# Ordering of reuse of the product ring buffers on the vector engine in the fused embedding, CIN and top-MLP kernel, plus a build-time printout of SBUF space

A Trainium2 kernel in raw Bass, reviewed for correctness before it was run.

## The reference

~~~python
import numpy as np
import jax
import jax.numpy as jnp
def _softmax(x, axis=-1):
    return jax.nn.softmax(x, axis=axis)
def _gelu(x):
    return jax.nn.gelu(x, approximate=True)
def _silu(x):
    return jax.nn.silu(x)
def _sigmoid(x):
    return jax.nn.sigmoid(x)
def _layernorm(x, axis=-1, eps=1e-05):
    m = jnp.mean(x, axis=axis, keepdims=True)
    v = jnp.var(x, axis=axis, keepdims=True)
    return (x - m) / jnp.sqrt(v + eps)
def _scatter_add(tgt, idx, src, axis=0):
    return tgt.at[idx].add(src)
def _segment_sum(src, seg, n):
    return jax.ops.segment_sum(src, seg, n)
kernel_name = 'mk_dlrm_tower_d1_rec_r8_a5d795'
def setup_inputs(seed: int=0):
    np.random.seed(seed)
    _w = jnp.asarray
    def _rec_inputs():
        import jax
        import jax.numpy as jnp
        _tk = jax.random.key(seed)
        dense_ctx = jax.random.normal(jax.random.fold_in(_tk, 190), (1024, 16), jnp.float32)
        ids = jnp.stack([jax.random.randint(jax.random.fold_in(_tk, 200 + f), (1024,), 0, v, jnp.int32) for f, v in enumerate([12500, 125000, 1250, 125000, 1000, 12500, 1000, 125000, 1000, 12500, 1250, 1250, 1250, 1000, 12500, 1000, 1000, 12500, 1000, 1250, 1000, 1250, 1250, 1250, 1000, 1000, 1000, 1250, 12500, 1000, 1250, 1250])], axis=1)
        tbl_0 = 0.05 * jax.random.normal(jax.random.fold_in(_tk, 500 + 0), (12500, 64), jnp.float32)
        tbl_1 = 0.05 * jax.random.normal(jax.random.fold_in(_tk, 500 + 1), (125000, 64), jnp.float32)
        tbl_2 = 0.05 * jax.random.normal(jax.random.fold_in(_tk, 500 + 2), (1250, 64), jnp.float32)
        tbl_3 = 0.05 * jax.random.normal(jax.random.fold_in(_tk, 500 + 3), (125000, 64), jnp.float32)
        tbl_4 = 0.05 * jax.random.normal(jax.random.fold_in(_tk, 500 + 4), (1000, 64), jnp.float32)
        tbl_5 = 0.05 * jax.random.normal(jax.random.fold_in(_tk, 500 + 5), (12500, 64), jnp.float32)
        tbl_6 = 0.05 * jax.random.normal(jax.random.fold_in(_tk, 500 + 6), (1000, 64), jnp.float32)
        tbl_7 = 0.05 * jax.random.normal(jax.random.fold_in(_tk, 500 + 7), (125000, 64), jnp.float32)
        tbl_8 = 0.05 * jax.random.normal(jax.random.fold_in(_tk, 500 + 8), (1000, 64), jnp.float32)
        tbl_9 = 0.05 * jax.random.normal(jax.random.fold_in(_tk, 500 + 9), (12500, 64), jnp.float32)
        tbl_10 = 0.05 * jax.random.normal(jax.random.fold_in(_tk, 500 + 10), (1250, 64), jnp.float32)
        tbl_11 = 0.05 * jax.random.normal(jax.random.fold_in(_tk, 500 + 11), (1250, 64), jnp.float32)
        tbl_12 = 0.05 * jax.random.normal(jax.random.fold_in(_tk, 500 + 12), (1250, 64), jnp.float32)
        tbl_13 = 0.05 * jax.random.normal(jax.random.fold_in(_tk, 500 + 13), (1000, 64), jnp.float32)
        tbl_14 = 0.05 * jax.random.normal(jax.random.fold_in(_tk, 500 + 14), (12500, 64), jnp.float32)
        tbl_15 = 0.05 * jax.random.normal(jax.random.fold_in(_tk, 500 + 15), (1000, 64), jnp.float32)
        tbl_16 = 0.05 * jax.random.normal(jax.random.fold_in(_tk, 500 + 16), (1000, 64), jnp.float32)
        tbl_17 = 0.05 * jax.random.normal(jax.random.fold_in(_tk, 500 + 17), (12500, 64), jnp.float32)
        tbl_18 = 0.05 * jax.random.normal(jax.random.fold_in(_tk, 500 + 18), (1000, 64), jnp.float32)
        tbl_19 = 0.05 * jax.random.normal(jax.random.fold_in(_tk, 500 + 19), (1250, 64), jnp.float32)
        tbl_20 = 0.05 * jax.random.normal(jax.random.fold_in(_tk, 500 + 20), (1000, 64), jnp.float32)
        tbl_21 = 0.05 * jax.random.normal(jax.random.fold_in(_tk, 500 + 21), (1250, 64), jnp.float32)
        tbl_22 = 0.05 * jax.random.normal(jax.random.fold_in(_tk, 500 + 22), (1250, 64), jnp.float32)
        tbl_23 = 0.05 * jax.random.normal(jax.random.fold_in(_tk, 500 + 23), (1250, 64), jnp.float32)
        tbl_24 = 0.05 * jax.random.normal(jax.random.fold_in(_tk, 500 + 24), (1000, 64), jnp.float32)
        tbl_25 = 0.05 * jax.random.normal(jax.random.fold_in(_tk, 500 + 25), (1000, 64), jnp.float32)
        tbl_26 = 0.05 * jax.random.normal(jax.random.fold_in(_tk, 500 + 26), (1000, 64), jnp.float32)
        tbl_27 = 0.05 * jax.random.normal(jax.random.fold_in(_tk, 500 + 27), (1250, 64), jnp.float32)
        tbl_28 = 0.05 * jax.random.normal(jax.random.fold_in(_tk, 500 + 28), (12500, 64), jnp.float32)
        tbl_29 = 0.05 * jax.random.normal(jax.random.fold_in(_tk, 500 + 29), (1000, 64), jnp.float32)
        tbl_30 = 0.05 * jax.random.normal(jax.random.fold_in(_tk, 500 + 30), (1250, 64), jnp.float32)
        tbl_31 = 0.05 * jax.random.normal(jax.random.fold_in(_tk, 500 + 31), (1250, 64), jnp.float32)
        _rk = jax.random.fold_in(_tk, 7)
        W_top1 = 0.0693375 * jax.random.normal(jax.random.fold_in(_tk, 801), (208, 512), jnp.float32)
        W_top2 = 0.0441942 * jax.random.normal(jax.random.fold_in(_tk, 802), (512, 256), jnp.float32)
        W_top3 = 0.0625 * jax.random.normal(jax.random.fold_in(_tk, 803), (256, 1), jnp.float32)
        b_top1 = jnp.zeros((512,), jnp.float32)
        b_top2 = jnp.zeros((256,), jnp.float32)
        return (dense_ctx, ids, tbl_0, tbl_1, tbl_2, tbl_3, tbl_4, tbl_5, tbl_6, tbl_7, tbl_8, tbl_9, tbl_10, tbl_11, tbl_12, tbl_13, tbl_14, tbl_15, tbl_16, tbl_17, tbl_18, tbl_19, tbl_20, tbl_21, tbl_22, tbl_23, tbl_24, tbl_25, tbl_26, tbl_27, tbl_28, tbl_29, tbl_30, tbl_31, W_top1, b_top1, W_top2, b_top2, W_top3)
    dense_ctx, ids, tbl_0, tbl_1, tbl_2, tbl_3, tbl_4, tbl_5, tbl_6, tbl_7, tbl_8, tbl_9, tbl_10, tbl_11, tbl_12, tbl_13, tbl_14, tbl_15, tbl_16, tbl_17, tbl_18, tbl_19, tbl_20, tbl_21, tbl_22, tbl_23, tbl_24, tbl_25, tbl_26, tbl_27, tbl_28, tbl_29, tbl_30, tbl_31, W_top1, b_top1, W_top2, b_top2, W_top3 = _rec_inputs()
    def _L0_rec_setup():
        import jax, jax.numpy as jnp
        import numpy as np
        B, F, D = (256, 32, 64)
        LAYER_SIZE = (128, 128)
        def _cin_layer(h, x0, W, b):
            bsz, H, d = h.shape
            M = x0.shape[1]
            z = jnp.einsum('bhd,bmd->bhmd', h, x0).reshape(bsz, H * M, d)
            out = jnp.einsum('bcd,oc->bod', z, W) + b[None, :, None]
            return jax.nn.relu(out)
        key = jax.random.key(seed)
        k1, k2, k3 = jax.random.split(key, 3)
        inputs = jax.random.normal(k1, (B, F, D), dtype=jnp.float32)
        W0 = jax.random.normal(k2, (LAYER_SIZE[0], F * F), dtype=jnp.float32) * 0.03
        b0 = jnp.zeros((LAYER_SIZE[0],), dtype=jnp.float32)
        W1 = jax.random.normal(k3, (LAYER_SIZE[1], LAYER_SIZE[0] // 2 * F), dtype=jnp.float32) * 0.03
        b1 = jnp.zeros((LAYER_SIZE[1],), dtype=jnp.float32)
        return {'inputs': inputs, 'W0': W0, 'b0': b0, 'W1': W1, 'b1': b1}
    _L0_rec_all = _L0_rec_setup()
    _L0_rec_in = {k: v for k, v in _L0_rec_all.items() if k in ('W0', 'b0', 'W1', 'b1')}
    del _L0_rec_all
    return {'dense_ctx': dense_ctx, 'ids': ids, 'tbl_0': tbl_0, 'tbl_1': tbl_1, 'tbl_2': tbl_2, 'tbl_3': tbl_3, 'tbl_4': tbl_4, 'tbl_5': tbl_5, 'tbl_6': tbl_6, 'tbl_7': tbl_7, 'tbl_8': tbl_8, 'tbl_9': tbl_9, 'tbl_10': tbl_10, 'tbl_11': tbl_11, 'tbl_12': tbl_12, 'tbl_13': tbl_13, 'tbl_14': tbl_14, 'tbl_15': tbl_15, 'tbl_16': tbl_16, 'tbl_17': tbl_17, 'tbl_18': tbl_18, 'tbl_19': tbl_19, 'tbl_20': tbl_20, 'tbl_21': tbl_21, 'tbl_22': tbl_22, 'tbl_23': tbl_23, 'tbl_24': tbl_24, 'tbl_25': tbl_25, 'tbl_26': tbl_26, 'tbl_27': tbl_27, 'tbl_28': tbl_28, 'tbl_29': tbl_29, 'tbl_30': tbl_30, 'tbl_31': tbl_31, 'W_top1': W_top1, 'b_top1': b_top1, 'W_top2': W_top2, 'b_top2': b_top2, 'W_top3': W_top3, 'L0_rec_W0': _L0_rec_in['W0'], 'L0_rec_b0': _L0_rec_in['b0'], 'L0_rec_W1': _L0_rec_in['W1'], 'L0_rec_b1': _L0_rec_in['b1']}
def reference(dense_ctx, ids, tbl_0, tbl_1, tbl_2, tbl_3, tbl_4, tbl_5, tbl_6, tbl_7, tbl_8, tbl_9, tbl_10, tbl_11, tbl_12, tbl_13, tbl_14, tbl_15, tbl_16, tbl_17, tbl_18, tbl_19, tbl_20, tbl_21, tbl_22, tbl_23, tbl_24, tbl_25, tbl_26, tbl_27, tbl_28, tbl_29, tbl_30, tbl_31, W_top1, b_top1, W_top2, b_top2, W_top3, L0_rec_W0, L0_rec_b0, L0_rec_W1, L0_rec_b1):
    import jax
    import jax.numpy as jnp
    def _L0_rec_ref(inputs, W0, b0, W1, b1):
        import jax, jax.numpy as jnp
        import numpy as np
        B, F, D = (256, 32, 64)
        LAYER_SIZE = (128, 128)
        def _cin_layer(h, x0, W, b):
            bsz, H, d = h.shape
            M = x0.shape[1]
            z = jnp.einsum('bhd,bmd->bhmd', h, x0).reshape(bsz, H * M, d)
            out = jnp.einsum('bcd,oc->bod', z, W) + b[None, :, None]
            return jax.nn.relu(out)
        out0 = _cin_layer(inputs, inputs, W0, b0)
        half = LAYER_SIZE[0] // 2
        next_hidden = out0[:, :half, :]
        direct0 = out0[:, half:, :]
        direct1 = _cin_layer(next_hidden, inputs, W1, b1)
        result = jnp.concatenate([direct0, direct1], axis=1)
        return jnp.sum(result, axis=-1)
    e = jnp.stack([tbl_0[ids[:, 0]], tbl_1[ids[:, 1]], tbl_2[ids[:, 2]], tbl_3[ids[:, 3]], tbl_4[ids[:, 4]], tbl_5[ids[:, 5]], tbl_6[ids[:, 6]], tbl_7[ids[:, 7]], tbl_8[ids[:, 8]], tbl_9[ids[:, 9]], tbl_10[ids[:, 10]], tbl_11[ids[:, 11]], tbl_12[ids[:, 12]], tbl_13[ids[:, 13]], tbl_14[ids[:, 14]], tbl_15[ids[:, 15]], tbl_16[ids[:, 16]], tbl_17[ids[:, 17]], tbl_18[ids[:, 18]], tbl_19[ids[:, 19]], tbl_20[ids[:, 20]], tbl_21[ids[:, 21]], tbl_22[ids[:, 22]], tbl_23[ids[:, 23]], tbl_24[ids[:, 24]], tbl_25[ids[:, 25]], tbl_26[ids[:, 26]], tbl_27[ids[:, 27]], tbl_28[ids[:, 28]], tbl_29[ids[:, 29]], tbl_30[ids[:, 30]], tbl_31[ids[:, 31]]], axis=1)
    z = _L0_rec_ref(e, L0_rec_W0, L0_rec_b0, L0_rec_W1, L0_rec_b1)
    z = z.reshape(z.shape[0], -1)
    h = jnp.concatenate([z, dense_ctx], axis=1)
    h = jnp.maximum(h @ W_top1 + b_top1, 0.0)
    h = jnp.maximum(h @ W_top2 + b_top2, 0.0)
    y = h @ W_top3
    return y
_drawn_inputs = setup_inputs
def setup_inputs(seed=0):
    import zlib
    import numpy as np
    out = dict(_drawn_inputs(seed))
    spreads = {'b_top1': (0.0, 2.0),
     'b_top2': (0.0, 2.0),
     'L0_rec_b0': (0.0, 0.1),
     'L0_rec_b1': (0.0, 0.605)}
    factors = {'tbl_0': 8.0,
     'tbl_1': 8.0,
     'tbl_2': 8.0,
     'tbl_3': 8.0,
     'tbl_4': 8.0,
     'tbl_5': 8.0,
     'tbl_6': 8.0,
     'tbl_7': 8.0,
     'tbl_8': 8.0,
     'tbl_9': 8.0,
     'tbl_10': 8.0,
     'tbl_11': 8.0,
     'tbl_12': 8.0,
     'tbl_13': 8.0,
     'tbl_14': 8.0,
     'tbl_15': 8.0,
     'tbl_16': 8.0,
     'tbl_17': 8.0,
     'tbl_18': 8.0,
     'tbl_19': 8.0,
     'tbl_20': 8.0,
     'tbl_21': 8.0,
     'tbl_22': 8.0,
     'tbl_23': 8.0,
     'tbl_24': 8.0,
     'tbl_25': 8.0,
     'tbl_26': 8.0,
     'tbl_27': 8.0,
     'tbl_28': 8.0,
     'tbl_29': 8.0,
     'tbl_30': 8.0,
     'tbl_31': 8.0,
     'L0_rec_W0': 8.0,
     'L0_rec_W1': 7.944,
     'dense_ctx': 21.377}
    for name, (base, spread) in spreads.items():
        noise = np.random.default_rng([zlib.crc32(name.encode()), seed]).standard_normal(out[name].shape)
        drawn = base * np.exp(spread * noise) if base else spread * noise
        out[name] = jnp.asarray(drawn.astype(out[name].dtype))
    for name, factor in factors.items():
        out[name] = (out[name] * factor).astype(out[name].dtype)
    return out
~~~

## The kernel before

This version failed with a data race:

~~~text
RaceCondition: Single-core race (core 0)
WRITE(prod1) without proper synchronization with prior op READ(prod1) which is DVE instruction #20, but this WRITE is only synchronized with DVE instructions through #17.
Prior Instruction I-568 : DVE TensorTensor wait:S[hi_ready]>=2 out=[dt.float32r@prod_lo1_set:[[2048, 128], [1, 2048]]] in=[dt.float32@prod1_set+2048:[[4096, 128], [1, 2048]], dt.float32@prod_hi1_set:[[2048, 128], [1, 2048]]] op=AluOpType.subtract  update:S[lo_ready]++1
Current Instruction I-571 : DVE TensorTensor wait:S[whole_used]>=2 out=[dt.float32@prod1_set:[[4096, 128], [1, 4096]]] in=[dt.float32@rot0_set:[[4096, 128], [1, 4096]], dt.float32@hid0_set+1024:[[4096, 128], [0, 4], [1, 1024]]] op=AluOpType.mult  update:S[prod_ready]++1
~~~

~~~python
import concourse.bass as bass
from concourse import mybir
from contextlib import ExitStack
VOCABS = [12500, 125000, 1250, 125000, 1000, 12500, 1000, 125000, 1000, 12500, 1250, 1250, 1250, 1000, 12500, 1000,
          1000, 12500, 1000, 1250, 1000, 1250, 1250, 1250, 1000, 1000, 1000, 1250, 12500, 1000, 1250, 1250]
P = 128
B = 1024
F = 32
D = 64
O = 128
HID = 64
CTX = 16
T1 = 512
T2 = 256
BS = 16
N = BS * D
NB = B // BS
BANK = 512
HALVES = N // BANK
R = 4
NT = 4
NHT = 4
RING = 2
UNITS0 = 1
UNITS1 = NHT
US = UNITS0 + UNITS1
HALFTURN = F // 2
CG = P // HALFTURN
CN = N // CG
FULL_STEP = [(1, 0), (0, 0), (1, 1), (1, 2), (1, 3)]
LAST_STEP = [(1, 0), (1, 1), (1, 2), (1, 3)]
L0_POS = FULL_STEP.index((0, 0))
TURN_AT = 2
TOP1_AT, TOP2_AT = 2, 3
SPLIT_FROM = 2
SPLIT_COLS = {0: 1 * BANK, 1: 4 * BANK}
def split_tiles(layer):
    return -(-SPLIT_COLS[layer] // N)
def unit_index(k, pos):
    return k * US + (UNITS0 + pos)
def build_tower(nc, table, ids, field_row, half_scale, w0_direct, w0_mirror, w0h_direct, w0h_mirror, w1,
                b0, b1, dense, wtop1, btop1, wtop2, btop2, wtop3, out):
    fp32 = mybir.dt.float32
    i32 = mybir.dt.int32
    f32r = mybir.dt.float32r
    ALU = mybir.AluOpType
    ACT = mybir.ActivationFunctionType
    ctx = ExitStack()
    with ctx:
        def sb(name, shape, dt=fp32):
            return ctx.enter_context(nc.sbuf_tensor(name, shape, dt))
        def pb(name, shape):
            return ctx.enter_context(nc.psum_tensor(name, shape, fp32))
        def sem(name):
            return ctx.enter_context(nc.semaphore(name))
        xs = nc.dram_tensor("xs", [NB, F + HALFTURN, N], fp32).ap()
        ids_sb = sb("ids_sb", [P, NB * 4], i32)
        row_of_field = sb("row_of_field", [P, 1], i32)
        rows = sb("rows", [P, NB * 4], i32)
        idx_now = [sb(f"idx_now{g}", [P, 4], i32) for g in range(2)]
        gathered = [sb(f"gathered{g}", [P, 4 * D]) for g in range(2)]
        base = [sb(f"base{b}", [P, 1, N]) for b in range(2)]
        rot = [sb(f"rot{b}", [P, NT, N]) for b in range(2)]
        hid = [sb(f"hid{b}", [P, NHT, N]) for b in range(2)]
        prod = [sb(f"prod{u}", [P, NT, N]) for u in range(RING)]
        prod_hi = [sb(f"prod_hi{u}", [P, (NT - SPLIT_FROM) * N], f32r) for u in range(RING)]
        prod_lo = [sb(f"prod_lo{u}", [P, (NT - SPLIT_FROM) * N], f32r) for u in range(RING)]
        turn_a = [sb(f"turn_a{b}", [P, CN]) for b in range(2)]
        turn_b = [sb(f"turn_b{b}", [P, CN]) for b in range(2)]
        turn = sb("turn", [P, CN])
        turn_hi = [sb(f"turn_hi{b}", [P, CN], f32r) for b in range(2)]
        turn_lo = [sb(f"turn_lo{b}", [P, CN], f32r) for b in range(2)]
        stack = [sb(f"stack{b}", [4 * HALFTURN, N], f32r) for b in range(2)]
        act0 = [sb(f"act0_{b}", [HID, N]) for b in range(2)]
        sums0 = sb("sums0", [P, BS])
        sums1 = sb("sums1", [P, BS])
        w0_sb = sb("w0_sb", [P, NT, O])
        half_sb = sb("half_sb", [P, 1])
        w1_sb = sb("w1_sb", [P, NHT, NT, O])
        w0_hi = sb("w0_hi", [P, 1, split_tiles(0), O], f32r)
        w0_lo = sb("w0_lo", [P, 1, split_tiles(0), O], f32r)
        w1_hi = sb("w1_hi", [P, NHT, split_tiles(1), O], f32r)
        w1_lo = sb("w1_lo", [P, NHT, split_tiles(1), O], f32r)
        w_turn = sb("w_turn", [4 * HALFTURN, O])
        w_turn_m = sb("w_turn_m", [4 * HALFTURN, O])
        w_stack = sb("w_stack", [4 * HALFTURN, O], f32r)
        w_turn_hi = sb("w_turn_hi", [4 * HALFTURN, O], f32r)
        b0_sb = sb("b0_sb", [O, 1])
        b1_sb = sb("b1_sb", [O, 1])
        w0m_sb = prod[0][:, 0, 0:NT * O].rearrange("p (t o) -> p t o", t=NT)
        pooled0 = sb("pooled0", [P, B])
        pooled1 = sb("pooled1", [P, B])
        wt1a = hid[0][:, 0, 0:T1]
        wt1b = hid[0][:, 0, T1:2 * T1]
        bt1 = sb("bt1", [P, T1 // P])
        wt2 = hid[0][:, 1, :].rearrange("p (c n) -> p c n", n=T2)
        bt2 = sb("bt2", [P, T2 // P])
        wt3 = sb("wt3", [P, T2 // P])
        top1 = rot[0][:, 0:T1 // P, :]
        top2 = hid[0][:, 2:2 + T2 // P, :]
        y_sb = base[0][0:1, 0, :]
        out0 = pb("out0", [O, N])
        out1 = [pb(f"out1_{b}", [O, N]) for b in range(2)]
        spare = pb("spare", [P, 2, BANK])
        tops = [out0[:, 0:BANK], out0[:, BANK:2 * BANK], spare[:, 0, :], spare[:, 1, :]]
        ids_in = sem("ids_in")
        rows_ready = sem("rows_ready")
        idx_ready = sem("idx_ready")
        gather_done = [sem(f"gather_done{g}") for g in range(2)]
        store_done = [sem(f"store_done{g}") for g in range(2)]
        w0_in = sem("w0_in")
        w1_in = sem("w1_in")
        wtop_in = sem("wtop_in")
        w0_summed = sem("w0_summed")
        w0_whole = sem("w0_whole")
        w0_ready = sem("w0_ready")
        w1_ready = sem("w1_ready")
        w0_hi_ready = sem("w0_hi_ready")
        w1_hi_ready = sem("w1_hi_ready")
        zeroed = sem("zeroed")
        head_loaded = [sem(f"head_loaded{b}") for b in range(2)]
        tail_loaded = [sem(f"tail_loaded{b}") for b in range(2)]
        whole_used = sem("whole_used")
        turn_loaded = [sem(f"turn_loaded{b}") for b in range(2)]
        turn_made = sem("turn_made")
        turn_hi_ready = sem("turn_hi_ready")
        turn_lo_ready = sem("turn_lo_ready")
        stack_loaded = [sem(f"stack_loaded{b}") for b in range(2)]
        stack_used = sem("stack_used")
        hid_loaded = [[sem(f"hid_loaded{b}_{h}") for h in range(NHT)] for b in range(2)]
        prod_ready = sem("prod_ready")
        hi_ready = sem("hi_ready")
        lo_ready = sem("lo_ready")
        prod_used = sem("prod_used")
        act0_ready = sem("act0_ready")
        sums0_ready = sem("sums0_ready")
        sums1_ready = sem("sums1_ready")
        pooled0_done = sem("pooled0_done")
        pooled1_done = sem("pooled1_done")
        top_ready = sem("top_ready")
        top_read = sem("top_read")
        y_out = sem("y_out")
        HEAD_DMAS = 3
        TAIL_DMAS = 2
        HID_DMAS = [1, 2, 1, 2]
        TOP = [(layer, s, m) for s in range(2) for layer, tiles in ((1, T1 // P), (2, T2 // P), (3, 1))
               for m in range(tiles)]
        bank_of = {x: 2 if x[0] == 3 else x[2] for x in TOP}
        block = ctx.enter_context(nc.Block())
        def at(k, ph, j, ahead):
            return k + ahead, (ph + ahead) % 2, j + (ph + ahead) // 2 + 1
        def steps(eng, step):
            for k in range(2):
                step(k, k, 0)
            with eng.Fori(1, NB // 2 - 2) as j:
                step(j * 2, 0, j)
                step(j * 2 + 1, 1, j)
            for k in range(NB - 4, NB):
                step(k, k % 2, k // 2)
        def wait(eng, s, value):
            if not isinstance(value, int) or value > 0:
                eng.wait_ge(s, value)
        def work_out(eng, *values):
            for value in values:
                if not isinstance(value, int):
                    eng.compute_val(value)
        @block.sync
        def _(sp):
            sp.dma_start(ids_sb[:, :], ids).then_inc(ids_in, 16)
            sp.dma_start(row_of_field[:, :], field_row).then_inc(ids_in, 16)
            def store(k, g, nth):
                sp.wait_ge(gather_done[g], nth * 64)
                lower = xs[k, 0:F, :].rearrange("m (b c) -> (m b) c", c=4 * D)
                upper = xs[k, F:F + HALFTURN, :].rearrange("m (b c) -> (m b) c", c=4 * D)
                sp.dma_start(lower, gathered[g][:, :]).then_inc(store_done[g], 16)
                sp.dma_start(upper, gathered[g][0:HALFTURN * 4, :]).then_inc(store_done[g], 16)
            def load_turn(k, b, nth):
                work_out(sp, nth * 32, k - 1)
                sp.wait_ge(store_done[b], nth * 32)
                wait(sp, turn_made, k - 1)
                sp.dma_start(turn_a[b][:, :],
                             xs[k, 0:HALFTURN, :].rearrange("m (c n) -> (m c) n", n=CN)).then_inc(turn_loaded[b], 16)
                sp.dma_start(turn_b[b][:, :],
                             xs[k, HALFTURN:F, :].rearrange("m (c n) -> (m c) n", n=CN)).then_inc(turn_loaded[b], 16)
            def load_rot(k, b, t, loaded):
                first = xs[k, R * t:F, :]
                src = bass.AP(tensor=first.tensor, offset=first.offset, ap=[[N, F], [N, R], [1, N]])
                sp.dma_start(rot[b][:, t, :], src).then_inc(loaded[b], 16)
            def load_base(k, b, nth):
                work_out(sp, unit_index(k - 3, L0_POS) + 1, nth * 32)
                wait(sp, prod_ready, unit_index(k - 3, L0_POS) + 1)
                sp.wait_ge(store_done[b], nth * 32)
                first = xs[k, 0:F, :]
                src = bass.AP(tensor=first.tensor, offset=first.offset, ap=[[N, F], [0, R], [1, N]])
                sp.dma_start(base[b][:, 0, :], src).then_inc(head_loaded[b], 16)
            def load_rots(k, b):
                wait(sp, prod_ready, unit_index(k - 1, 0))
                load_rot(k, b, 0, head_loaded)
                load_rot(k, b, 1, head_loaded)
                load_rot(k, b, 2, tail_loaded)
                load_rot(k, b, 3, tail_loaded)
            def spread_hidden(k, b):
                work_out(sp, k + 1, unit_index(k - 1, 0))
                sp.wait_ge(act0_ready, k + 1)
                wait(sp, prod_ready, unit_index(k - 1, 0))
                for h in range(NHT):
                    s, q = h // 2, h % 2
                    for dst, src, rows_ in (((0, 0, F),) if q == 0 else
                                            ((0, HALFTURN, HALFTURN), (HALFTURN, 0, HALFTURN))):
                        rows_sb = act0[b][F * s + src:F * s + src + rows_, :]
                        part = rows_sb.ap[0][0]
                        sp.dma_start(
                            hid[b][R * dst:R * (dst + rows_), h, :],
                            bass.AP(tensor=rows_sb.tensor, offset=rows_sb.offset, ap=[[part, rows_], [0, R], [1, N]]),
                        ).then_inc(hid_loaded[b][h], 16)
            def copy_stack(k, b):
                work_out(sp, k + 1, k - 1)
                sp.wait_ge(turn_lo_ready, k + 1)
                wait(sp, stack_used, k - 1)
                for g in range(4):
                    rows_of_part = stack[b][g * HALFTURN:(g + 1) * HALFTURN, :].bitcast(fp32)
                    sp.dma_start(rows_of_part.rearrange("m (c n) -> m c n", n=CN),
                                 (turn_hi, turn_lo)[g % 2][b][:, :].bitcast(fp32)).then_inc(stack_loaded[b], 16)
            for dst, src in ((w0_sb[:, :, :], w0_direct), (w0m_sb, w0_mirror), (w_turn[:, :], w0h_direct),
                             (w_turn_m[:, :], w0h_mirror), (half_sb[:, :], half_scale), (b0_sb[:, :], b0)):
                sp.dma_start(dst, src).then_inc(w0_in, 16)
            sp.dma_start(w1_sb[:, :, :, :], w1).then_inc(w1_in, 16)
            sp.dma_start(b1_sb[:, :], b1).then_inc(w1_in, 16)
            store(0, 0, 1)
            load_turn(0, 0, 1)
            load_base(0, 0, 1)
            load_rots(0, 0)
            copy_stack(0, 0)
            store(1, 1, 1)
            load_turn(1, 1, 1)
            load_base(1, 1, 1)
            load_rots(1, 1)
            copy_stack(1, 1)
            spread_hidden(0, 0)
            store(2, 0, 2)
            load_turn(2, 0, 2)
            sp.wait_ge(zeroed, 1)
            sp.dma_start(pooled0[0:CTX, :], dense).then_inc(wtop_in, 16)
            sp.dma_start(bt1[:, :], btop1).then_inc(wtop_in, 16)
            sp.dma_start(bt2[:, :], btop2).then_inc(wtop_in, 16)
            sp.dma_start(wt3[:, :], wtop3).then_inc(wtop_in, 16)
            def step(k, ph, j):
                last = k if isinstance(k, int) else 0
                if last + 3 < NB:
                    store(*at(k, ph, j, 3))
                    load_turn(*at(k, ph, j, 3))
                if last + 2 < NB:
                    load_base(*at(k, ph, j, 2))
                if last + 1 < NB:
                    spread_hidden(*at(k, ph, j, 1)[:2])
                if last + 2 < NB:
                    copy_stack(*at(k, ph, j, 2)[:2])
                    load_rots(*at(k, ph, j, 2)[:2])
            steps(sp, step)
            sp.wait_ge(zeroed, 2)
            sp.dma_start(wt1a[0:CTX, :], wtop1[HID + O:HID + O + CTX, :]).then_inc(wtop_in, 16)
            sp.dma_start(wt1a[HID:P, :], wtop1[0:HID, :]).then_inc(wtop_in, 16)
            sp.dma_start(wt1b, wtop1[HID:HID + O, :]).then_inc(wtop_in, 16)
            sp.dma_start(wt2, wtop2).then_inc(wtop_in, 16)
            sp.wait_ge(top_read, len(TOP))
            sp.dma_start(out, y_sb[:, :]).then_inc(y_out, 16)
            sp.wait_ge(y_out, 16)
        @block.gpsimd
        def _(pool):
            pool.wait_ge(ids_in, 32)
            nc.gpsimd.tensor_tensor(rows[:, :], ids_sb[:, :], row_of_field[:, 0:1].to_broadcast([P, NB * 4]),
                                    ALU.add).then_inc(rows_ready, 1)
            def pick(k, g):
                nc.gpsimd.tensor_copy(idx_now[g][:, :], rows[:, bass.ds(k * 4, 4)]).then_inc(idx_ready, 1)
            def gather(k, g, before, more=True):
                wait(pool, store_done[g], before * 32)
                if more:
                    wait(pool, gather_done[1 - g], (before + g) * 64)
                    pool.wait_ge(idx_ready, k + 1)
                    pick(k + 1, 1 - g)
                else:
                    pool.wait_ge(idx_ready, k + 1)
                for s in range(4):
                    nc.gpsimd.indirect_dma_start(
                        out=gathered[g][:, s * D:(s + 1) * D], out_offset=None, in_=table,
                        in_offset=bass.IndirectOffsetOnAxis(ap=idx_now[g][:, s:s + 1], axis=0),
                    ).then_inc(gather_done[g], 16)
            pool.wait_ge(rows_ready, 1)
            pick(0, 0)
            gather(0, 0, 0)
            gather(1, 1, 0)
            with pool.Fori(1, NB // 2 - 1) as j:
                gather(j * 2, 0, j)
                gather(j * 2 + 1, 1, j)
            gather(NB - 2, 0, NB // 2 - 1)
            gather(NB - 1, 1, NB // 2 - 1, more=False)
        @block.vector
        def _(dve):
            nc.vector.memset(pooled0[:, :], 0.0).then_inc(zeroed, 1)
            def make_turn(k, b, nth):
                dve.wait_ge(turn_loaded[b], nth * 32)
                wait(dve, turn_lo_ready, k)
                nc.vector.tensor_tensor(turn[:, :], turn_a[b][:, :], turn_b[b][:, :], ALU.mult).then_inc(turn_made, 1)
            def low_turn(k, b, nth):
                if not (isinstance(nth, int) and nth == 1):
                    dve.wait_ge(stack_loaded[b], (nth - 1) * 64)
                dve.wait_ge(turn_hi_ready, k + 1)
                nc.vector.tensor_tensor(turn_lo[b][:, :], turn[:, :], turn_hi[b][:, :].bitcast(fp32),
                                        ALU.subtract).then_inc(turn_lo_ready, 1)
            def product(index, slot, factor, tiles, first=0, last=NT):
                if first == 0:
                    wait(dve, whole_used, index - RING + 1)
                a = nc.vector.tensor_tensor(prod[slot][:, first:last, :], tiles[:, first:last, :],
                                            factor.to_broadcast([P, last - first, N]), ALU.mult)
                if last == NT:
                    a.then_inc(prod_ready, 1)
            def layer0_product(index, slot, b, nth):
                dve.wait_ge(head_loaded[b], nth * HEAD_DMAS * 16)
                product(index, slot, base[b][:, 0:1, :], rot[b], 0, 2)
                dve.wait_ge(tail_loaded[b], nth * TAIL_DMAS * 16)
                product(index, slot, base[b][:, 0:1, :], rot[b], 2, NT)
            def low_part(index, slot, layer):
                dve.wait_ge(hi_ready, index + 1)
                c = slice(0, SPLIT_COLS[layer])
                split = prod[slot][:, SPLIT_FROM:NT, :].rearrange("p t n -> p (t n)")[:, c]
                nc.vector.tensor_tensor(prod_lo[slot][:, c], split, prod_hi[slot][:, c].bitcast(fp32),
                                        ALU.subtract).then_inc(lo_ready, 1)
            dve.wait_ge(w0_in, 16 * 6)
            nc.vector.tensor_tensor(w0_sb[:, :, :], w0_sb[:, :, :], w0m_sb, ALU.add).then_inc(w0_summed, 1)
            nc.vector.tensor_tensor(w_turn[:, :], w_turn[:, :], w_turn_m[:, :], ALU.add).then_inc(w0_summed, 1)
            dve.wait_ge(w0_summed, 2)
            nc.vector.tensor_scalar(w0_sb[:, 0, :], w0_sb[:, 0, :], half_sb[:, 0:1], None,
                                    ALU.mult).then_inc(w0_whole, 1)
            half = 2 * HALFTURN
            nc.vector.tensor_copy(w_turn_hi[:, :], w_turn[:, :]).then_inc(w0_whole, 1)
            nc.vector.tensor_copy(w_stack[0:half, :], w_turn[0:half, :]).then_inc(w0_ready, 1)
            dve.wait_ge(w0_whole, 2)
            nc.vector.tensor_tensor(w_stack[half:2 * half, :], w_turn[half:2 * half, :],
                                    w_turn_hi[half:2 * half, :].bitcast(fp32), ALU.subtract).then_inc(w0_ready, 1)
            dve.wait_ge(w0_hi_ready, 1)
            nc.vector.tensor_tensor(w0_lo[:, 0, :, :], w0_sb[:, SPLIT_FROM:SPLIT_FROM + split_tiles(0), :],
                                    w0_hi[:, 0, :, :].bitcast(fp32), ALU.subtract).then_inc(w0_ready, 1)
            dve.wait_ge(w1_hi_ready, 1)
            nc.vector.tensor_tensor(w1_lo[:, :, :, :], w1_sb[:, :, SPLIT_FROM:SPLIT_FROM + split_tiles(1), :],
                                    w1_hi[:, :, :, :].bitcast(fp32), ALU.subtract).then_inc(w1_ready, 1)
            make_turn(0, 0, 1)
            low_turn(0, 0, 1)
            layer0_product(0, 0, 0, 1)
            low_part(0, 0, 0)
            make_turn(1, 1, 1)
            low_turn(1, 1, 1)
            def step(k, ph, j):
                number = k if isinstance(k, int) else 0
                first = isinstance(k, int) and k == 0
                order = FULL_STEP if number < NB - 1 else LAST_STEP
                _, b, nth = at(k, ph, j, 0)
                if order is LAST_STEP:
                    dve.wait_ge(prod_ready, unit_index(k, 0))
                    nc.vector.memset(wt1a, 0.0).then_inc(zeroed, 1)
                before = None if first else FULL_STEP[-1]
                for pos, x in enumerate(order):
                    index, slot = unit_index(k, pos), (UNITS0 + ph + pos) % RING
                    if x[0] == 1:
                        h = x[1]
                        dve.wait_ge(hid_loaded[b][h], nth * HID_DMAS[h] * 16)
                        product(index, slot, hid[b][:, h:h + 1, :], rot[b])
                    else:
                        layer0_product(index, slot, *at(k, ph, j, 1)[1:])
                    if before:
                        low_part(index - 1, 1 - slot, before[0])
                    before = x
                    if pos == TURN_AT and number + 2 < NB:
                        make_turn(*at(k, ph, j, 2))
                    if pos == TURN_AT + 1 and number + 2 < NB:
                        low_turn(*at(k, ph, j, 2))
                if order is LAST_STEP:
                    low_part(index, slot, before[0])
            steps(dve, step)
        @block.tensor
        def _(pe):
            banks = [slice(h * BANK, (h + 1) * BANK) for h in range(HALVES)]
            def terms_of(x, slot):
                layer, u = x
                w, w_hi, w_lo = ((w0_sb, w0_hi[:, 0, :, :], w0_lo[:, 0, :, :]),
                                 (w1_sb[:, u, :, :], w1_hi[:, u, :, :], w1_lo[:, u, :, :]))[layer]
                split = [(t, h) for t in range(SPLIT_FROM, NT) for h in range(HALVES)]
                split = split[:SPLIT_COLS[layer] // BANK]
                whole = [(h, w[:, t, :], prod[slot][:, t, banks[h]])
                         for t in range(NT) for h in range(HALVES) if (t, h) not in split]
                parts = []
                for t in range(split_tiles(layer)):
                    for wp, z in ((w_hi, prod_hi[slot]), (w_hi, prod_lo[slot]), (w_lo, prod_hi[slot])):
                        parts += [(h, wp[:, t, :], z[:, (t * HALVES + h) * BANK:(t * HALVES + h + 1) * BANK])
                                  for h in range(HALVES) if (SPLIT_FROM + t, h) in split]
                return whole, parts
            def whole_part(x, index, slot, acc):
                whole, parts = terms_of(x, slot)
                used = [h for h, _, _ in whole + parts]
                pe.wait_ge(prod_ready, index + 1)
                for n, (h, w, z) in enumerate(whole):
                    mm = nc.tensor.matmul(acc[:, banks[h]], w, z, start=x == (1, 0) and h not in used[:n],
                                          stop=x == (0, 0) and h not in used[n + 1:])
                mm.then_inc(whole_used, 1)
            def split_part(x, index, slot, acc):
                _, parts = terms_of(x, slot)
                used = [h for h, _, _ in parts]
                pe.wait_ge(lo_ready, index + 1)
                for n, (h, w, z) in enumerate(parts):
                    mm = nc.tensor.matmul(acc[:, banks[h]], w, z, start=False,
                                          stop=x in ((0, 0), (1, NHT - 1)) and h not in used[n + 1:])
                mm.then_inc(prod_used, 1)
            def turn_pairs(k, b, nth):
                pe.wait_ge(stack_loaded[b], nth * 64)
                wait(pe, sums0_ready, k)
                for h in range(HALVES):
                    mm = nc.tensor.matmul(out0[:, h * BANK:(h + 1) * BANK], w_stack[:, :],
                                          stack[b][:, h * BANK:(h + 1) * BANK], start=True, stop=False)
                mm.then_inc(stack_used, 1)
            pe.wait_ge(w0_ready, 3)
            turn_pairs(0, 0, 1)
            whole_part((0, 0), 0, 0, out0)
            split_part((0, 0), 0, 0, out0)
            pe.wait_ge(w1_in, 32)
            pe.wait_ge(w1_ready, 1)
            def halves(s):
                return slice(s * BANK, (s + 1) * BANK)
            def free_bank(x):
                before = [n for n, y in enumerate(TOP[:TOP.index(x)]) if bank_of[y] == bank_of[x]]
                if before:
                    pe.wait_ge(top_read, before[-1] + 1)
                elif bank_of[x] < 2:
                    pe.wait_ge(sums0_ready, NB)
            def open_top1(s):
                pe.wait_ge(wtop_in, 16 * 8)
                pe.wait_ge(pooled0_done, NB * (s + 1) // 2)
                for m in range(T1 // P):
                    free_bank((1, s, m))
                    nc.tensor.matmul(tops[m], wt1a[:, m * P:(m + 1) * P], pooled0[:, halves(s)],
                                     start=True, stop=False)
            def top(s, layer):
                if layer == 1:
                    pe.wait_ge(pooled1_done, NB * (s + 1) // 2)
                    for m in range(T1 // P):
                        nc.tensor.matmul(tops[m], wt1b[:, m * P:(m + 1) * P], pooled1[:, halves(s)],
                                         start=False, stop=True).then_inc(top_ready, 1)
                    return
                terms = (T1 if layer == 2 else T2) // P
                for m in range(T2 // P if layer == 2 else 1):
                    x = (layer, s, m)
                    free_bank(x)
                    for c in range(terms):
                        pe.wait_ge(top_read, TOP.index((layer - 1, s, c)) + 1)
                        if layer == 2:
                            mm = nc.tensor.matmul(tops[bank_of[x]], wt2[:, c, m * P:(m + 1) * P],
                                                  top1[:, c, halves(s)], start=c == 0, stop=c == terms - 1)
                        else:
                            mm = nc.tensor.matmul(tops[bank_of[x]][0:1, :], wt3[:, c:c + 1],
                                                  top2[:, c, halves(s)], start=c == 0, stop=c == terms - 1)
                    mm.then_inc(top_ready, 1)
            def step(k, ph, j):
                number = k if isinstance(k, int) else 0
                order = FULL_STEP if number < NB - 1 else LAST_STEP
                _, b, _ = at(k, ph, j, 0)
                wait(pe, sums1_ready, k - 1)
                before = None if isinstance(k, int) and k == 0 else (FULL_STEP[-1], out1[1 - b])
                for pos, x in enumerate(order):
                    index, slot = unit_index(k, pos), (UNITS0 + ph + pos) % RING
                    acc = out1[b] if x[0] == 1 else out0
                    if x[0] == 0:
                        turn_pairs(*at(k, ph, j, 1))
                    whole_part(x, index, slot, acc)
                    if before:
                        split_part(before[0], index - 1, 1 - slot, before[1])
                    before = (x, acc)
                    if order is LAST_STEP and pos == TOP1_AT:
                        open_top1(0)
                        top(0, 1)
                    if order is LAST_STEP and pos == TOP2_AT:
                        split_part(x, index, slot, acc)
                        top(0, 2)
            steps(pe, step)
            top(0, 3)
            open_top1(1)
            top(1, 1)
            top(1, 2)
            top(1, 3)
        @block.scalar
        def _(act):
            def high_part(index, slot, layer):
                act.wait_ge(prod_ready, index + 1)
                wait(act, prod_used, index - RING + 1)
                c = slice(0, SPLIT_COLS[layer])
                split = prod[slot][:, SPLIT_FROM:NT, :].rearrange("p t n -> p (t n)")[:, c]
                nc.scalar.copy(prod_hi[slot][:, c], split).then_inc(hi_ready, 1)
            def high_turn(k, b, nth):
                act.wait_ge(turn_made, k + 1)
                if not (isinstance(nth, int) and nth == 1):
                    act.wait_ge(stack_loaded[b], (nth - 1) * 64)
                nc.scalar.copy(turn_hi[b][:, :], turn[:, :]).then_inc(turn_hi_ready, 1)
            def relu0(k, b, nth, summed):
                act.wait_ge(prod_used, summed)
                if not (isinstance(nth, int) and nth == 1):
                    for h in range(NHT):
                        act.wait_ge(hid_loaded[b][h], (nth - 1) * HID_DMAS[h] * 16)
                nc.scalar.activation(act0[b][0:HID, :], out0[0:HID, :], ACT.Relu,
                                     bias=b0_sb[0:HID, 0:1]).then_inc(act0_ready, 1)
            def pool0(k, b, first, last):
                if first == 0:
                    wait(act, pooled0_done, k)
                for s in range(first, last):
                    c = slice(s * D, (s + 1) * D)
                    a = nc.scalar.activation(out0[HID:P, c], out0[HID:P, c], ACT.Relu, bias=b0_sb[HID:P, 0:1],
                                             accum_out=sums0[HID:P, s:s + 1])
                if last == BS:
                    a.then_inc(sums0_ready, 1)
                    act.wait_ge(sums0_ready, k + 1)
                    nc.scalar.copy(pooled0[HID:P, bass.ds(k * BS, BS)], sums0[HID:P, :]).then_inc(pooled0_done, 1)
            def pool1(k, b, first, last, summed=None):
                if first == 0:
                    act.wait_ge(prod_used, summed)
                    wait(act, pooled1_done, k)
                for s in range(first, last):
                    c = slice(s * D, (s + 1) * D)
                    a = nc.scalar.activation(out1[b][:, c], out1[b][:, c], ACT.Relu, bias=b1_sb[:, 0:1],
                                             accum_out=sums1[:, s:s + 1])
                if last == BS:
                    a.then_inc(sums1_ready, 1)
                    act.wait_ge(sums1_ready, k + 1)
                    nc.scalar.copy(pooled1[:, bass.ds(k * BS, BS)], sums1[:, :]).then_inc(pooled1_done, 1)
            act.wait_ge(w0_whole, 2)
            nc.scalar.copy(w0_hi[:, 0, :, :],
                           w0_sb[:, SPLIT_FROM:SPLIT_FROM + split_tiles(0), :]).then_inc(w0_hi_ready, 1)
            act.wait_ge(w1_in, 32)
            nc.scalar.copy(w1_hi[:, :, :, :],
                           w1_sb[:, :, SPLIT_FROM:SPLIT_FROM + split_tiles(1), :]).then_inc(w1_hi_ready, 1)
            high_turn(0, 0, 1)
            high_part(0, 0, 0)
            high_turn(1, 1, 1)
            relu0(0, 0, 1, 1)
            pool0(0, 0, 0, BS)
            POOL1_AT = {1: (0, 8), 3: (8, 12), 4: (12, BS)}
            RELU0_AT = 2
            POOL0_AT = {2: (0, 6), 3: (6, 11), 4: (11, BS)}
            def step(k, ph, j):
                number = k if isinstance(k, int) else 0
                first = isinstance(k, int) and k == 0
                order = FULL_STEP if number < NB - 1 else LAST_STEP
                nk, nb, nnth = at(k, ph, j, 1)
                for pos, (layer, _) in enumerate(order):
                    high_part(unit_index(k, pos), (UNITS0 + ph + pos) % RING, layer)
                    if pos == TURN_AT and number + 2 < NB:
                        high_turn(*at(k, ph, j, 2))
                    if pos == RELU0_AT and order is FULL_STEP:
                        relu0(nk, nb, nnth, unit_index(k, L0_POS) + 1)
                    if pos in POOL1_AT and not first:
                        pool1(k - 1, nb, *POOL1_AT[pos], unit_index(k, 0))
                    if pos in POOL0_AT and order is FULL_STEP:
                        pool0(nk, nb, *POOL0_AT[pos])
                if order is LAST_STEP:
                    pool1(k - 1, nb, *POOL1_AT[US - 1], unit_index(k, 0))
            steps(act, step)
            act.wait_ge(wtop_in, 16 * 8)
            def top(s, layer):
                for n, x in enumerate(TOP):
                    if (x[0], x[1]) != (layer, s):
                        continue
                    m, cols = x[2], slice(s * BANK, (s + 1) * BANK)
                    act.wait_ge(top_ready, n + 1)
                    if layer == 3:
                        nc.scalar.copy(y_sb[0:1, cols], tops[bank_of[x]][0:1, :]).then_inc(top_read, 1)
                    else:
                        dst, bias = ((top1, bt1), (top2, bt2))[layer - 1]
                        nc.scalar.activation(dst[:, m, cols], tops[bank_of[x]], ACT.Relu,
                                             bias=bias[:, m:m + 1]).then_inc(top_read, 1)
            top(0, 1)
            top(0, 2)
            pool1(NB - 1, (NB - 1) % 2, 0, BS, unit_index(NB - 1, len(LAST_STEP)))
            for s, layer in ((0, 3), (1, 1), (1, 2), (1, 3)):
                top(s, layer)
def kernel(**inputs):
    import numpy as np
    import concourse.bacc as bacc
    from concourse.bass_utils import run_bass_kernel_spmd
    f32 = np.dtype("float32")
    i32 = np.dtype("int32")
    a = {name: np.asarray(value) for name, value in inputs.items()}
    p = np.arange(P)
    i, r = p // R, p % R
    starts = np.concatenate([[0], np.cumsum(VOCABS)[:-1]]).astype(i32)
    field_row = starts[i].reshape(P, 1)
    half_scale = np.where(r == 0, 0.5, 1.0).astype(f32).reshape(P, 1)
    t = np.arange(NT)
    field = (i[:, None] + R * t[None, :] + r[:, None]) % F
    first = np.repeat(i[:, None], NT, axis=1)
    hq = np.arange(NHT)
    hidden = F * (hq // 2)[None, :] + (i[:, None] + HALFTURN * (hq % 2)[None, :]) % F
    chunk = hidden[:, :, None] * F + field[:, None, :]
    ih = np.arange(4 * HALFTURN) % HALFTURN
    ids = a["ids"].reshape(NB, 4, 4, F).transpose(3, 1, 0, 2).reshape(P, NB * 4)
    W0T = a["L0_rec_W0"].T
    W1T = a["L0_rec_W1"].T
    arrays = {
        "table": np.concatenate([a[f"tbl_{f}"] for f in range(F)], axis=0),
        "ids": ids,
        "field_row": field_row,
        "half_scale": half_scale,
        "w0_direct": W0T[first * F + field],
        "w0_mirror": W0T[field * F + first],
        "w0h_direct": W0T[ih * F + ih + HALFTURN],
        "w0h_mirror": W0T[(ih + HALFTURN) * F + ih],
        "w1": W1T[chunk],
        "b0": a["L0_rec_b0"].reshape(O, 1),
        "b1": a["L0_rec_b1"].reshape(O, 1),
        "dense": a["dense_ctx"].T,
        "wtop1": a["W_top1"],
        "btop1": a["b_top1"].reshape(T1 // P, P).T,
        "wtop2": a["W_top2"].reshape(T1 // P, P, T2).transpose(1, 0, 2),
        "btop2": a["b_top2"].reshape(T2 // P, P).T,
        "wtop3": a["W_top3"].reshape(T2 // P, P).T,
    }
    arrays = {name: np.ascontiguousarray(v) for name, v in arrays.items()}
    nc = bacc.Bacc("TRN2", target_bir_lowering=False, num_devices=1)
    aps = {name: nc.dram_tensor(name, v.shape, mybir.dt.from_np(v.dtype), kind="ExternalInput").ap()
           for name, v in arrays.items()}
    y = nc.dram_tensor("y", (1, B), mybir.dt.from_np(f32), kind="ExternalOutput").ap()
    build_tower(nc, out=y, **aps)
    res = run_bass_kernel_spmd(nc, [arrays], core_ids=[0])
    return res.results[0]["y"].reshape(B, 1)
~~~

## The change

The product of a new unit may overwrite a ring slot only after the subtraction that reads the old product for its low part has completed. The change adds a wait on `lo_ready` beside the existing wait on `whole_used`, so the tensor engine's whole tiles and the vector engine's own subtraction are both finished before the slot is rewritten. A print at build time reports how much SBUF is left, to judge whether a deeper ring would fit.

~~~diff
--- before.py
+++ after.py
@@ -145,8 +145,9 @@
         HID_DMAS = [1, 2, 1, 2]
         TOP = [(layer, s, m) for s in range(2) for layer, tiles in ((1, T1 // P), (2, T2 // P), (3, 1))
                for m in range(tiles)]
         bank_of = {x: 2 if x[0] == 3 else x[2] for x in TOP}
+        print("SBUFLEFT", nc.sbuf_bytes_remaining, nc.sbuf_base)
         block = ctx.enter_context(nc.Block())
         def at(k, ph, j, ahead):
             return k + ahead, (ph + ahead) % 2, j + (ph + ahead) // 2 + 1
         def steps(eng, step):
@@ -309,8 +310,9 @@
                                         ALU.subtract).then_inc(turn_lo_ready, 1)
             def product(index, slot, factor, tiles, first=0, last=NT):
                 if first == 0:
                     wait(dve, whole_used, index - RING + 1)
+                    wait(dve, lo_ready, index - RING + 1)
                 a = nc.vector.tensor_tensor(prod[slot][:, first:last, :], tiles[:, first:last, :],
                                             factor.to_broadcast([P, last - first, N]), ALU.mult)
                 if last == NT:
                     a.then_inc(prod_ready, 1)
~~~

## The check

The check is the build for the chip, then a run in the instruction-level simulator with its race detector on. The run must end, and the outputs must be finite and agree with the reference within bounds. The ways it can end:

A. it passes
B. a data race: two accesses to the same memory (SBUF, PSUM or DRAM) that nothing orders, a PSUM bank conflict among them
C. a semaphore race: a wait that different increments can meet, or an increment or clear that is not ordered with a wait and can change what the wait sees
D. deadlock or hang: instructions wait on each other for ever, whether the build finds the cycle, the simulator stops, or the run times out
E. NaN or inf turns up in an output or on the way
F. wrong values: finite, but they differ from the reference by more than the check allows
G. a read of memory that was never written or still holds another tile's data, or an access out of bounds
H. the build refuses the kernel: no space, an operand or instruction that the hardware rules do not allow, or a check of the builder such as low-precision accumulation
I. the chip stops the program with an error

## The review, before the run

**The reported race.** Unit 3 writes `prod[1]` while `low_part(1)`, on the same engine, may still be reading it. `whole_used >= 2` covers only the tensor engine's whole tiles. The new line is `wait(dve, lo_ready, index - RING + 1)`. For index 3 it waits for 2, which is `low_part(0)` and `low_part(1)` complete. Only `low_part` increments `lo_ready`, once per unit and in order.

**Could the new wait block for ever?** The issue order is product(i-1), low_part(i-2), product(i), so the awaited increment always comes from an earlier instruction.
- Index 0 gives -1 and index 1 gives 0; both are skipped as integers.
- Index 2 needs 1, and `low_part(0, 0, 0)` sits in the prologue.
- Index 316, first of the last step, needs 315. `low_part(314)` was issued in step 62 at position 4.
- In the loop, the value equals the one already used for `whole_used`.

`low_part(i-2)` itself needs `high_part(i-2)`, which needs `prod_used >= i-3`, so there is no cycle.

**Other accesses to the ring.**
- ACT's read of `prod[slot]` is ordered because `low_part` waits on `hi_ready`.
- `prod_hi` is rewritten after `prod_used >= index - 1`, and the matching `split_part` waited on `lo_ready`.
- `prod_lo` is covered through `hi_ready`, which follows that `prod_used` wait.
- `layer0_product` writes in two pieces. Only the second increments `prod_ready`, and the waits stand before the first.

**Loads.**
- `load_rots(k)` waits for `prod_ready >= 5k-4`. The last reader of block k-2 is index 5k-5, so this is exact.
- `load_base(2)` has a negative wait that is skipped. SP has already passed `act0_ready >= 1` in `spread_hidden(0, 0)`, which implies product 0 is done.
- `load_base(3)` waits for 3, and block 1's layer-0 product is index 2.
- Each step loads `hid` after the end of step k-2, and `act0` is rewritten after the `hid_loaded` counts.
- `turn`, `turn_hi`, `turn_lo` and `stack` are each guarded by the next stage's count (`turn_lo_ready`, `stack_loaded`, `stack_used`).
- Gather and store counts are 64 and 32 per trip and match their waits.

**PSUM.** `out0`, two `out1` and `spare` fill eight banks. `turn_pairs(k)` waits for `sums0_ready >= k`, and step k waits for `sums1_ready >= k-1`. Accumulation groups open once per bank: layer 0 in `turn_pairs`, layer 1 in unit (1,0). The interleaved split part of the previous block goes to the other `out1`.

**Tail.**
- There are 320 units, and the last `pool1` waits for `unit_index(NB - 1, 4)` = 320.
- `wt1a` aliases `hid[0]`, last read at index 315. The memset waits for `prod_ready >= 316`, and SP waits for `zeroed >= 2`.
- `wtop_in` gets eight DMAs, and the wait is for 128.
- `top1`, `top2` and `y_sb` alias buffers of even blocks that are already finished. The order of `TOP` agrees with the order on PE and ACT.

**Space, layouts, numerics.** SBUF comes to about 194 KB per partition, inside the roughly 208 KiB that the Trainium skill's "SBUF — State Buffer" page gives as usable. Rotations read DRAM row 46 at most, out of 48. Offsets 0 to 15 plus the half turn cover each pair once, with the diagonal halved. The high/low split drops only the low×low product in the split tiles. `pooled0` is zeroed before its partial fills, so nothing unwritten is read.

**Least trusted place.** The print of `nc.sbuf_bytes_remaining` and `nc.sbuf_base` would stop the build if either attribute did not exist; no line here proves that they do. After that comes the part of the run past unit 3, which the earlier failure never reached. The counts above close it on paper.

Chances: A 84%, B 5%, C 1%, D 2%, E 0.5%, F 3%, G 0.5%, H 3.5%, I 0.5%.

Forecast: A

## The result

The version passed the check.

## Why

**The wait removes the reported race.** The tool named `wait:S[whole_used]>=2` on the rewriting product. That value is `index - RING + 1` with index 3. In block 0, index 3 is position 2 and slot `(UNITS0 + ph + pos) % RING` = 1. The prior reader had `wait:S[hi_ready]>=2`, so it is `low_part` of index 1, also slot 1.

`whole_used` fell short as a proxy for that reader. In the loop the order on the tensor engine is `split_part` of unit i-4, `whole_part` of unit i-2, then `split_part` of unit i-3, and `split_part` waits on `lo_ready`. Having `whole_used >= i-1` therefore proves the subtractions only through unit i-4, while the slot of unit i-2 is the one about to be rewritten. At index 3 it proves them through unit 0, because `split_part` of unit 0 stands in the prologue before `whole_part` of unit 1, so there it was one unit short.

The added `wait(dve, lo_ready, index - RING + 1)` asks for `lo_ready >= 2` at index 3. Only `low_part` increments that semaphore, once per unit and in order, so 2 means units 0 and 1 have been subtracted.

Index 2 was covered even before. Product 1 waits on `hid_loaded`, which follows `act0_ready`, which follows `act.wait_ge(prod_used, summed)` with 1. That in turn follows `split_part` of unit 0 and its `lo_ready` wait.

**The wait cannot block its own engine.** From product(3) on, the vector engine issues product(i-1), low_part(i-2), product(i), and for product(2) `low_part(0)` stands in the prologue, so the awaited increment is always earlier in its stream. Indexes 0 and 1 ask for -1 and 0, which `wait` skips. `low_part(i-2)` needs `high_part(i-2)`, which needs `prod_used >= i-3`, all from older units.

**Two small slips, both not run.**
- `index - RING` would ask for 1 at index 3. Unit 0 already meets that, so the reported race would stay.
- `index - RING + 2` would ask for 2 at index 2. In code order product(2) stands first and `low_part` of unit 1 stands after it on the same engine. The product would wait for an increment that its own engine can issue only later, and the kernel would hang.

**The neighbouring buffers keep their order.**
- `prod_hi` is rewritten after `wait(act, prod_used, index - RING + 1)`. The `split_part` that raised that count had itself waited on `lo_ready`, so both readers are done.
- `prod_lo` is rewritten after `hi_ready >= index + 1`, which stands behind that same `prod_used` wait.
- `w0m_sb` lies in `prod[0]`. Its one reader on the vector engine is followed by `dve.wait_ge(w0_summed, 2)` before the first product.
- The tail aliases hold by count. There are 320 units, the memset of `wt1a` waits for `prod_ready >= 316`, and the last `pool1` waits for `prod_used >= 320`.

**What decides.** The version before failed on this one pair. The version after differs by this wait and a print, and it passed. That settles that the wait is enough for the named pair and that the detector found no other race in this run.

It does not settle how near the output came to its bound, what the print showed, or whether the added wait costs time. Why each other buffer is safe rests on reading the code; no run with one of those waits removed is shown.

## On a chip

A simulator pass does not show how the chip rounds the float32r copies that feed `prod_hi` and `w1_hi`, on which the high/low split depends; nothing shown measures that. The Trainium skill's "VectorE: DVE Perf Modes" page says the drain after each vector instruction does not make a same-engine read-after-write safe, so the explicit same-engine waits are worth keeping on hardware; the write-after-read case fixed here is not measured there.

## The review in hindsight

The forecast was right. The step that decided it was working the new wait at index 3 ("`low_part(0)` and `low_part(1)` complete") and then testing the issue order "product(i-1), low_part(i-2), product(i)" to show that the awaited increment is always earlier on the same engine. Together these closed both the old race and the new danger of a hang.

One thing was left thin. The review said that `whole_used >= 2` covers only the tensor engine's whole tiles, but it did not work out what that wait implies at second hand: the `split_part` calls that stand before that `whole_part` on the tensor engine, hence the subtractions through unit 0 at index 3 and through unit i-4 afterwards. That chain was short by one unit at index 3 and by two in the loop, and the one through `hid_loaded` shows why index 2 was not the pair reported.

The print of `nc.sbuf_bytes_remaining` and `nc.sbuf_base` was fairly flagged as unproved by any line; the pass shows that the build accepts it.

## What to carry to other kernels

When a ring slot has readers on several engines, list every reader, the writer's own engine included, and check that the writer's waits cover each one, by its own completion count or through a chain of waits. A semaphore from one reader may cover another only at second hand and one or more units late, so work out with numbers which unit it proves. When a same-engine wait is added, check that the awaited increment is issued earlier in that engine's stream for the first, second and last trips.
